# A change to a kernel

A Trainium2 kernel in Tile. Each change is traced through the code before it is run; then its result is given, and at the end why.

## The inputs

From the reference program:

~~~python
kernel_name = 'mk_perceiver_d2_seqx_r2_5f44da'
~~~

The reference program's inputs, by name, type and shape:

~~~text
x: float32 [1, 256, 512]
ctx_1024: float32 [1, 25088, 512]
L0_xattn_W: float32 [512, 1024]
L0_xattn_b: float32 [512]
L0_attn_Wqkv: float32 [1536, 512]
L0_attn_bqkv: float32 [1536]
L0_attn_Wo: float32 [512, 512]
L0_attn_bo: float32 [512]
L0_ffn_gate_w: float32 [16, 512]
L0_ffn_gate_bias: float32 [16]
L0_ffn_w1: float32 [16, 384, 512]
L0_ffn_w2: float32 [16, 512, 384]
L0_ffn_w3: float32 [16, 384, 512]
L0_ffn_ws1: float32 [384, 512]
L0_ffn_ws2: float32 [512, 384]
L0_ffn_ws3: float32 [384, 512]
L1_xattn_Wq: float32 [512, 512]
L1_xattn_bq: float32 [512]
L1_xattn_Wk: float32 [512, 512]
L1_xattn_bk: float32 [512]
L1_xattn_Wv: float32 [512, 512]
L1_xattn_bv: float32 [512]
L1_xattn_Wo: float32 [512, 512]
L1_xattn_bo: float32 [512]
L1_attn_w_qkv: float32 [512, 1536]
L1_attn_b_qkv: float32 [1536]
L1_attn_w_o: float32 [512, 512]
L1_attn_b_o: float32 [512]
L1_ffn_gate_w: float32 [512, 8]
L1_ffn_gate_b: float32 [8]
L1_ffn_w1: float32 [8, 512, 2048]
L1_ffn_b1: float32 [8, 2048]
L1_ffn_w2: float32 [8, 2048, 512]
L1_ffn_b2: float32 [8, 512]
L1_ffn_ln_g: float32 [512]
L1_ffn_ln_b: float32 [512]
~~~

## The kernel

This version passes the check below. Parts that the changes do not touch are left out, as marked.

~~~python
import math
from contextlib import ExitStack
import concourse.bass as bass
import concourse.tile as tile
from concourse import mybir
from concourse.masks import make_identity
from concourse._compat import with_exitstack
F32 = mybir.dt.float32
AF = mybir.ActivationFunctionType
ALU = mybir.AluOpType
AX = mybir.AxisListType
PSUM = bass.MemoryType.PSUM
P = 128
D = 512
NT = 256
T = NT // P
DC = D // P
H = 16
HD = D // H
Q = H // 4
JC = 512
SUB = JC // P
NPRE = 9
LN_EPS = 1e-5
SCALE = 1.0 / math.sqrt(HD)
HB = D // 2
(R_L0X_B, R_L0A_BV, R_L0A_BO, R_L1X_BV, R_L1X_BO, R_L1A_BV, R_L1A_BO, R_LN_G, R_LN_B) = range(9)
C_L0A_BQ, C_L0A_BK, C_L1X_BQ, C_L1X_BK, C_L1A_BQ, C_L1A_BK = range(6)
NCOLS = 6
# ... lines 30 to 37 left out
):
    nc = tc.nc
    NCH = ctx_d.shape[0]
    NE0 = l0e_d.shape[0] - 1
    I0 = 384
    IC0 = I0 // P
    NE1, NHF = l1e_d.shape[0], l1e_d.shape[1]
    FH = l1b1_d.shape[2] // NHF * P
    FC = FH // P
    const = ctx.enter_context(tc.tile_pool(name="const", bufs=1))
    work = ctx.enter_context(tc.tile_pool(name="work", bufs=2))
    small = ctx.enter_context(tc.tile_pool(name="small", bufs=4))
    psum = ctx.enter_context(tc.tile_pool(name="psum", bufs=2, space=PSUM))
    ring = [f"b{k}" for k in range(6)]
    def take(what, shape=None):
        home = ring.pop(0)
        return psum.tile(shape or [P, 512], F32, tag=home, name=f"ps_{what}", bufs=1), home
    def give(home):
        ring.append(home)
    def ps_mm(shape=None):
        tile, home = take("mm", shape)
        give(home)
        return tile
    ps_sc = ps_mm
    def ps_ac(shape=None):
        return psum.tile(shape or [P, 512], F32, tag="ac", name="ps_ac", bufs=2)
    ctp_scope = ExitStack()
    ctp = ctp_scope.enter_context(tc.tile_pool(name="ctp", bufs=3, side="right"))
    ctx_scope = ExitStack()
    kvp = ctx_scope.enter_context(tc.tile_pool(name="kvp", bufs=3, side="right"))
    dram = ctx_scope.enter_context(
        tc.tile_pool(name="dram", bufs=1, space=bass.MemoryType.DRAM)
    )
    early_scope = ExitStack()
    early = early_scope.enter_context(tc.tile_pool(name="early", bufs=2, side="right"))
    l0_scope = ExitStack()
    l0 = l0_scope.enter_context(tc.tile_pool(name="l0", bufs=1))
    x = const.tile([P, T, D], F32, name="x")
    rows = {}
    def load_rows(pool, first, last):
        part = pool.tile([P, last + 1 - first, D], F32, name=f"rows{first}")
        nc.gpsimd.dma_start(out=part, in_=rows_d[first : last + 1].partition_broadcast(P))
        for k in range(first, last + 1):
            rows[k] = part[:, k - first, :]
    load_rows(kvp, R_L1X_BV, R_L1X_BO)
    grow = const.tile([P, NE0 + NE1], F32, name="grow")
    nc.gpsimd.dma_start(out=grow, in_=gate_rows_d.partition_broadcast(P))
    cols = const.tile([P, NCOLS, DC], F32, name="cols")
    nc.gpsimd.dma_start(out=cols, in_=cols_d)
    l0g_w = const.tile([P, DC, NE0], F32, name="l0g_w")
    nc.gpsimd.dma_start(out=l0g_w, in_=l0g_w_d)
    l1g_w = const.tile([P, DC, NE1], F32, name="l1g_w")
    nc.gpsimd.dma_start(out=l1g_w, in_=l1g_w_d)
    eps = const.tile([P, 1], F32, name="eps")
    nc.vector.memset(eps, LN_EPS)
    ident, low, ones, iota = (
        const.tile([P, P], F32, name=n) for n in ("ident", "low", "ones", "iota")
    )
    tri = const.tile([P, NE0, NE0], F32, name="tri")
    band = const.tile([P, 2 * P], F32, name="band")
# ... lines 98 to 119 left out
        def __lshift__(self, ins):
            tc.keep_in_program_order(ins)
    queue = InOrder()
    def norm_stats(src):
        st = small.tile([P, 6], F32, tag="bn_st", name="bn_st")
        nc.vector.bn_stats(out=st, in_=src)
        mv = small.tile([P, 2], F32, tag="bn_mv", name="bn_mv")
        nc.vector.bn_aggr(out=mv, in_=st)
        sd = small.tile([P, 1], F32, tag="bn_sd", name="bn_sd")
        nc.scalar.activation(sd, mv[:, 1:2], AF.Sqrt, bias=eps)
        rs = small.tile([P, 1], F32, tag="bn_rs", name="bn_rs")
        nc.vector.reciprocal(rs, sd)
        return mv[:, 0:1], rs
    def norm_T(roll=0, fill=None, untransposed=None, then=None):
        xT = work.tile([P, DC, NT], F32, tag="xT", name="xT", bufs=1)
        for t in range(T):
            mean, rs = norm_stats(x[:, t, :])
            xn = work.tile([P, D], F32, tag="xn", name="xn")
# ... lines 138 to 153 left out
    def add_row(row):
        for t in range(T):
            nc.vector.tensor_add(x[:, t, :], x[:, t, :], rows[row])
# ... lines 157 to 169 left out
    def project_out(oT, w):
        for t in range(T):
            ps = ps_mm()
            for dc in range(DC):
                queue << nc.tensor.matmul(
                    ps, oT[:, dc, t * P : (t + 1) * P], w[:, dc, :],
                    start=dc == 0, stop=dc == DC - 1,
                )
            nc.vector.tensor_add(x[:, t, :], x[:, t, :], ps)
    def self_attention(xT, wo, col_q, row_v, row_o, blocks, load_qkv, fill):
        with tc.tile_pool(name="sa", bufs=1) as sa:
            v = sa.tile([P, T, D], F32, name="v_sa")
            oT = sa.tile([P, DC, NT], F32, name="oT")
            qT = sa.tile([P, DC, NT], F32, name="qT_sa")
            kT = sa.tile([P, DC, NT], F32, name="kT_sa")
            with tc.tile_pool(name="saw", bufs=1) as saw:
# ... lines 186 to 198 left out
            with tc.tile_pool(name="sas", bufs=2) as sas:
# ... lines 200 to 202 left out
    def attention_blocks(sas, qT, kT, v, oT, blocks, fill):
        def weights(t, qp):
# ... lines 205 to 217 left out
            e = sas.tile([P, 4, 2, nk], F32, tag="e_sa", name="e_sa", padded_shape=[P, 4, 2, 256])
            nm = small.tile([P, 4, 2], F32, tag="nm_sa", name="nm_sa")
            sm = small.tile([P, 4, 2], F32, tag="sm_sa", name="sm_sa")
            for r in range(4):
                s = sas.tile([P, 2, nk], F32, tag="s_sa", name="s_sa", padded_shape=[P, 2, 256])
# ... lines 223 to 231 left out
            rc = small.tile([P, 4, 2], F32, tag="rc_sa", name="rc_sa")
# ... lines 233 to 238 left out
        def attend(t, qp, e):
            keys, _ = blocks[t]
            pT = sas.tile([P, 4, 2, 2, P], F32, tag="pT", name="pT", bufs=1)
# ... lines 242 to 260 left out
        pending = None
# ... lines 262 to 270 left out
    def window_attention(xT, wqkv, wo, col_q, row_v, row_o):
        wq, wk, wv = wqkv
        HT = P // 2
        with tc.tile_pool(name="wa", bufs=1) as wa, tc.tile_pool(name="was", bufs=2) as was:
            v, v_swapped = (wa.tile([P, T, D], F32, name=n) for n in ("v_wa", "v_swapped"))
            qT, kT, oT = (wa.tile([P, DC, NT], F32, name=n) for n in ("qT_wa", "kT_wa", "oT_wa"))
# ... lines 277 to 291 left out
            def weights(qp):
# ... lines 293 to 304 left out
                e = was.tile([P, 4, 2 * T, HT], F32, tag="e_wa", name="e_wa")
                nm, sm, rc = (was.tile([P, 4, 2 * T], F32, tag=n, name=n) for n in ("nm_wa", "sm_wa", "rc_wa"))
# ... lines 307 to 319 left out
            def transposed(e):
                pT = was.tile([P, 4, T, P], F32, tag="pT_wa", name="pT_wa")
# ... lines 322 to 378 left out
    def rank_of(pool, vals, shape):
        n = shape[-1]
        pairs = [*shape, n]
        if len(shape) == 2:
            other, own, earlier = vals.unsqueeze(1), vals.unsqueeze(2), tri[:, :n, :n]
        else:
            other, own, earlier = vals.unsqueeze(2), vals.unsqueeze(3), tri[:, :n, :n].unsqueeze(1)
        gt = pool.tile(pairs, F32, tag=f"gt{n}", name="gt", bufs=1)
        eq = pool.tile(pairs, F32, tag=f"eq{n}", name="eq", bufs=1)
        nc.vector.tensor_tensor(eq, other.to_broadcast(pairs), own.to_broadcast(pairs), ALU.is_equal)
        nc.vector.tensor_tensor(gt, other.to_broadcast(pairs), own.to_broadcast(pairs), ALU.is_gt)
        nc.vector.tensor_mul(eq, eq, earlier.to_broadcast(pairs))
        nc.vector.tensor_add(gt, gt, eq)
        rank = pool.tile(shape, F32, name="rank", bufs=1)
        nc.vector.tensor_reduce(rank, gt, AX.X, ALU.add)
        return rank
    def places_of(pool, chosen, n):
        ps = ps_mm([P, 2, T, n])
        for k, w in enumerate((low, ones)):
            queue << nc.tensor.matmul(ps[:, k], w, chosen, start=True, stop=True)
        count = pool.tile([P, 2, T, n], F32, name="count", bufs=1)
        nc.vector.tensor_copy(count, ps)
        place, total = count[:, 0], pool.tile([P, n], F32, name="total", bufs=1)
        assert T == 2
        nc.vector.tensor_add(total, count[:, 1, 0, :], count[:, 1, 1, :])
        nc.vector.tensor_add(place[:, 1, :], place[:, 1, :], count[:, 1, 0, :])
        return place, total
    def logits(w, n):
        ps = ps_mm([P, T, n])
        def make(xT, t):
            for dc in range(DC):
                queue << nc.tensor.matmul(
                    ps[:, t, :], xT[:, dc, t * P : (t + 1) * P], w[:, dc, :],
                    start=dc == 0, stop=dc == DC - 1,
                )
        return ps, make
    def quarter(t, i, j):
        return t[:, 2 * i : 2 * i + 2, HB * j : HB * (j + 1)]
    whole = [kvp.tile([P, DC, D], F32, name=f"whole{k}", bufs=1) for k in range(2)]
    sums = [kvp.tile([P, 4, 2, HB], F32, name=f"sums{k}", bufs=1) for k in range(2)]
    W_A11, W_A12, W_A22, W_S1, W_S2, W_S3, W_S4 = range(7)
    def weight(k, a):
        if a >= W_S1:
            return sums[k][:, a - W_S1]
        return quarter(whole[k], int(a == W_A12 or a == W_A22), int(a == W_A22))
    def load_weights(k, matrix, ct=None, c=None):
        for j in range(2):
            half = slice(2 * j, 2 * j + 2)
            nc.sync.dma_start(out=whole[k][:, half, :], in_=l1x_w_d[:, matrix, half, :])
            if ct is not None:
                nc.sync.dma_start(out=ct[:, half, :], in_=ctx_d[c][:, half, :])
        a21 = quarter(whole[k], 0, 1)
        nc.vector.tensor_add(weight(k, W_S1), a21, weight(k, W_A22))
        nc.vector.tensor_sub(weight(k, W_S2), weight(k, W_S1), weight(k, W_A11))
        nc.vector.tensor_sub(weight(k, W_S3), weight(k, W_A11), a21)
        nc.vector.tensor_sub(weight(k, W_S4), weight(k, W_A12), weight(k, W_S2))
    def key_bias(i):
        return cols[:, C_L1X_BK, 2 * i : 2 * i + 2].unsqueeze(2).to_broadcast([P, 2, HB])
    def value_bias(i):
        return rows[R_L1X_BV][:, HB * i : HB * (i + 1)].unsqueeze(1).to_broadcast([P, 2, HB])
    dbk = kvp.tile([P, 2], F32, name="dbk", bufs=1)
    nc.vector.tensor_sub(dbk, cols[:, C_L1X_BK, 2:4], cols[:, C_L1X_BK, 0:2])
    dbv = kvp.tile([P, HB], F32, name="dbv", bufs=1)
    nc.vector.tensor_sub(dbv, rows[R_L1X_BV][:, HB:], rows[R_L1X_BV][:, :HB])
    def chunk_sums(ct):
        ts = ctp.tile([P, 4, 2, HB], F32, tag="ts", name="ts", bufs=2)
        def steps():
            b11, b12, b21, b22 = (quarter(ct, i, j) for i in range(2) for j in range(2))
            for k, (a, b) in enumerate(((b12, b11), (b22, ts[:, 0]), (b22, b12), (ts[:, 1], b21))):
                queue << nc.gpsimd.tensor_sub(ts[:, k], a, b)
                yield
        return ts, steps()
    def full(ps, fixed, moving, start, stop):
        queue << nc.tensor.matmul(ps, fixed, moving, start=start, stop=stop)
    def narrow(ps, fixed, moving, start, stop):
        for r in range(4):
            part = slice(32 * r, 32 * r + 32)
            queue << nc.tensor.matmul(
                ps[part], fixed[:, part], moving, start=start, stop=stop, skip_group_check=True
            )
    def seven(ct, ts, out, is_key, times_of):
        def times(a, b):
            ps, home = take("kv", [P, 2, HB])
            w = weight(0 if is_key else 1, a)
            fixed, moving = (w, b) if is_key else (b, w)
            for m in range(2):
                for d in range(2):
                    times_of(ps[:, m, :], fixed[:, d, m * P : (m + 1) * P], moving[:, d, :], d == 0, d == 1)
            return ps, home
        def c(i, j):
            return quarter(out, i, j) if is_key else quarter(out, j, i)
# ... lines 470 to 489 left out
    csum = const.tile([P, DC, NCH], F32, name="csum")
    kv_d = [dram.tile([2, P, DC * JC], F32, name=f"kv{c}") for c in range(NPRE)]
    summed = set()
    def chunk_sum(c, ct):
        if c in summed:
            return
        summed.add(c)
        for dc in range(DC):
            junk = early.tile([P, JC], F32, tag="junk", name="junk")
            nc.scalar.activation(junk, ct[:, dc, :], AF.Identity, accum_out=csum[:, dc, c : c + 1])
    def load_sum(c):
        if c % 5 in (1, 3):
            ct = early.tile([P, DC, JC], F32, tag="cs", name="cs")
        else:
            ct = ctp.tile([P, DC, JC], F32, tag="ct", name="ct")
        nc.sync.dma_start(out=ct, in_=ctx_d[c])
        chunk_sum(c, ct)
    def early_load(c):
        if c + 1 < FIRST:
            ct = early.tile([P, DC, JC], F32, tag="ck", name="ck")
        else:
            ct = ctp.tile([P, DC, JC], F32, tag="ct", name="ct")
        if c == 0:
            load_weights(0, 1, ct, c)
        else:
            nc.sync.dma_start(out=ct, in_=ctx_d[c])
        chunk_sum(c, ct)
        loaded[c] = ct, *chunk_sums(ct)
    loaded = {}
    def early_chunk(c):
        ct, ts, steps = loaded[c]
        for _ in steps:
            pass
        kT = kvp.tile([P, DC, JC], F32, tag="kT", name="kT", bufs=2)
        for part in range(2):
            if part == 0:
                out = kvp.tile([P, DC, JC], F32, tag="kT", name="kT", bufs=2)
            else:
                out = kvp.tile([P, SUB, D], F32, tag="v", name="v", bufs=2)
# ... lines 529 to 536 left out
    def store():
        for to, out in unstored:
            queue << nc.gpsimd.dma_start(out=to, in_=out)
        unstored.clear()
    FIRST = 7
# ... lines 542 to 548 left out
    l0w = l0a_scope.enter_context(tc.tile_pool(name="l0w", bufs=1))
    l0a_wo = l0w.tile([P, DC, D], F32, name="l0a_wo")
    l0xw_scope = ExitStack()
    l0xw = l0xw_scope.enter_context(tc.tile_pool(name="l0xw", bufs=1))
    l0x_w = l0xw.tile([P, 2 * DC, D], F32, name="l0x_w")
# ... lines 554 to 561 left out
        for _ in units:
# ... lines 563 to 571 left out
    def early_rest():
        yield from early_chunk(FIRST - 1)
        for c in range(FIRST, NPRE):
            if c + 1 < NPRE:
                early_load(c + 1)
            yield from early_chunk(c)
    unmade = early_rest()
    def early_fill(n):
        for _ in range(2 * n):
            next(unmade, 0)
    for _ in range(9):
        next(unmade)
    add_row(R_L0X_B)
    for t in range(T):
        ps = ps_mm()
# ... lines 587 to 590 left out
        nc.vector.tensor_add(x[:, t, :], x[:, t, :], ps)
    nc.sync.dma_start(out=l0a_wo, in_=l0a_wo_d)
    cmean = const.tile([P, DC], F32, name="cmean")
    nc.vector.tensor_reduce(cmean, csum, AX.X, ALU.add)
    nc.vector.tensor_scalar(cmean, cmean, 1.0 / (NCH * JC), None, ALU.mult)
    cmean_b = work.tile([P, D], F32, tag="tmp", name="cmean_b").rearrange("p (c j) -> p c j", c=DC)
    nc.vector.tensor_copy(cmean_b, cmean.unsqueeze(2).to_broadcast([P, DC, P]))
    ps = ps_mm()
    for k in range(DC):
        queue << nc.tensor.matmul(ps, cmean_b[:, k, :], l0x_w[:, DC + k, :], start=k == 0, stop=k == DC - 1)
# ... lines 601 to 603 left out
    def l0a_qkv(pool):
        w = pool.tile([P, DC, 3 * D], F32, name="l0a_wqkv")
        nc.sync.dma_start(out=w, in_=l0a_wqkv_d)
        return [w[:, :, k * D : (k + 1) * D] for k in range(3)]
    self_attention(
        lambda: norm_T(fill=early_fill), l0a_wo, C_L0A_BQ, R_L0A_BV, R_L0A_BO,
        [([0], band[:, P:]), ([0, 1], band)], l0a_qkv, fill=early_fill,
    )
# ... lines 612 to 614 left out
    moe0 = moe_scope.enter_context(tc.tile_pool(name="moe0", bufs=2))
    ps = ps_mm([P, P])
    queue << nc.tensor.matmul(ps, ones, low, start=True, stop=True)
    nc.vector.tensor_copy(iota, ps)
    NDENSE = (4 * NT) // (P + 1)
    NSPARSE = NE0 - NDENSE
    xns = []
    TE = [P, T, NE0]
    ps, make = logits(l0g_w, NE0)
    xT = norm_T(fill=early_fill, untransposed=xns)
    for t in range(T):
        make(xT, t)
    def mini(shape, name, dtype=F32):
        return moe0.tile(shape, dtype, name=name, bufs=1)
    def expert_weights(which):
        w13 = moe0.tile([P, 2, DC, I0], F32, tag="we0", name="we0", bufs=3)
        w2 = ctp.tile([P, DC, JC], F32, tag="ct", name="we0o")[:, :IC0, :]
        a = 2 * DC * I0
        for to, part in ((w13.rearrange("p k c i -> p (k c i)"), slice(a)), (w2.rearrange("p i h -> p (i h)"), slice(a, None))):
            if isinstance(which, int):
                nc.sync.dma_start(out=to, in_=l0e_d[which, :, part])
            else:
                nc.sync.dma_start(
                    out=to, in_=l0e_d[bass.ds(which, 1), :, part].rearrange("a p w -> p (a w)")
                )
        return w13[:, 0], w13[:, 1], w2
    def hidden(weights):
        w1, w3, w2 = weights
        hT = moe0.tile([P, IC0, NT], F32, tag="hT0", name="hT0")
        for ic in range(IC0):
            gu = ps_sc([P, 2, NT])
            for k, wk in enumerate((w1, w3)):
                for dc in range(DC):
                    queue << nc.tensor.matmul(
                        gu[:, k, :], wk[:, dc, ic * P : (ic + 1) * P], xT[:, dc, :],
                        start=dc == 0, stop=dc == DC - 1,
                    )
            sg = moe0.tile([P, IC0 * P], F32, tag="sg", name="sg")
            nc.scalar.activation(sg[:, :NT], gu[:, 0, :], AF.Silu)
            nc.vector.tensor_mul(hT[:, ic, :], sg[:, :NT], gu[:, 1, :])
        return hT, w2
    def add_outputs(hT, w2, gates):
        for t in range(T):
            ps = ps_ac()
            for ic in range(IC0):
                queue << nc.tensor.matmul(
                    ps, hT[:, ic, t * P : (t + 1) * P], w2[:, ic, :],
                    start=ic == 0, stop=ic == IC0 - 1,
                )
            if gates is not None:
                nc.vector.scalar_tensor_tensor(
                    x[:, t, :], ps, gates[:, t, :], x[:, t, :], ALU.mult, ALU.add
                )
            else:
                nc.vector.tensor_add(x[:, t, :], x[:, t, :], ps)
    shared_weights = expert_weights(NE0)
    score, sb = mini(TE, "score"), mini(TE, "sb")
    nc.scalar.activation(score, ps, AF.Sigmoid)
    nc.vector.tensor_add(sb, score, grow[:, :NE0].unsqueeze(1).to_broadcast(TE))
    g = sb.rearrange("p t (g e) -> p (t g) e", g=4)
    pair = mini([P, T * 4, 6], "pair")
    nc.vector.tensor_add(pair[:, :, 0:3], g[:, :, 0:3], g[:, :, 1:4])
    nc.vector.tensor_add(pair[:, :, 3:5], g[:, :, 0:2], g[:, :, 2:4])
    nc.vector.tensor_add(pair[:, :, 5:6], g[:, :, 0:1], g[:, :, 3:4])
    gs = mini([P, T, 4], "gs")
    nc.vector.tensor_reduce(gs.rearrange("p t g -> p (t g)"), pair, AX.X, ALU.max)
    gm, below = mini([P, T, 4], "gm"), mini([P, T, 4], "below")
    nc.vector.tensor_scalar(gm, rank_of(moe0, gs, [P, T, 4]), 2.0, None, ALU.is_lt)
    nc.vector.tensor_scalar(below, gm, 1.0, 1e30, ALU.subtract, ALU.mult)
    m = mini(TE, "msk")
    m3 = m.rearrange("p t (g e) -> p (t g) e", g=4)
    by_group = [P, T * 4, 4]
    nc.vector.tensor_mul(m3, g, gm.rearrange("p t g -> p (t g)").unsqueeze(2).to_broadcast(by_group))
    nc.vector.tensor_add(m3, m3, below.rearrange("p t g -> p (t g)").unsqueeze(2).to_broadcast(by_group))
    sel = mini(TE, "sel")
    nc.vector.tensor_scalar(sel, rank_of(moe0, m, TE), 4.0, None, ALU.is_lt)
    early_fill(2)
    expert_i = mini([1, NE0], "expert_i", mybir.dt.int32)
    gates, place1 = mini(TE, "gates"), mini([P, T, NSPARSE], "place1")
    def slots():
        places, counts = places_of(moe0, sel, NE0)
        EE = [P, NE0, NE0]
        order = rank_of(moe0, counts, [P, NE0])
        there = mini(EE, "there")
        nc.vector.tensor_tensor(
            there, order.unsqueeze(1).to_broadcast(EE), iota[:, :NE0].unsqueeze(2).to_broadcast(EE), ALU.is_equal
        )
        number, expert = mini([1, NE0, NE0], "number"), mini([1, NE0], "expert")
        nc.vector.tensor_mul(number, there[0:1], iota[0:1, :NE0].unsqueeze(1).to_broadcast([1, NE0, NE0]))
        nc.vector.tensor_reduce(expert, number, AX.X, ALU.add)
        nc.vector.tensor_copy(expert_i, expert)
        w, den = mini(TE, "w0"), mini([P, T], "den")
        nc.vector.tensor_mul(w, score, sel)
        nc.vector.tensor_reduce(den, w, AX.X, ALU.add)
        nc.vector.tensor_scalar(den, den, 1e-20, None, ALU.add)
        nc.vector.reciprocal(den, den)
        nc.vector.scalar_tensor_tensor(
            w, w, 2.5, den.unsqueeze(2).to_broadcast(TE), ALU.mult, ALU.mult
        )
        chosen1 = mini(TE, "chosen1")
        nc.vector.scalar_tensor_tensor(chosen1, places, 1.0, sel, ALU.add, ALU.mult)
        picked = moe0.tile([P, T, NE0, NE0], F32, tag=f"gt{NE0}", name="picked", bufs=1)
        for to, of, first in ((gates, w, 0), (place1, chosen1, NDENSE)):
            shape = [P, T, NE0 - first, NE0]
            nc.vector.tensor_mul(
                picked[:, :, first:, :], of.unsqueeze(2).to_broadcast(shape),
                there[:, first:, :].unsqueeze(1).to_broadcast(shape),
            )
            nc.vector.tensor_reduce(to, picked[:, :, first:, :], AX.X, ALU.add)
        nc.vector.tensor_scalar(place1, place1, -1.0, None, ALU.add)
    slots()
    early_fill(NPRE * 7)
    store()
    pending = [*hidden(shared_weights), None]
    def slot_weights(s):
        e = nc.values_load(
            expert_i[0:1, s : s + 1], engines=(mybir.EngineType.SP,), min_val=0, max_val=NE0 - 1,
            skip_runtime_bounds_check_because="the sum over a row of zeros with a single one, times the index",
        )
        return expert_weights(e)
    def gathered(s):
        g, gw = (moe0.tile([P, T, P], F32, tag=n, name=n) for n in ("g0", "gw0"))
        for t in range(T):
            at = place1[:, t, s - NDENSE : s - NDENSE + 1]
            nc.vector.tensor_scalar(g[:, t, :], iota, at, None, ALU.is_equal)
            nc.vector.tensor_scalar(gw[:, t, :], iota, at, gates[:, t, s : s + 1], ALU.is_equal, ALU.mult)
        ps = ps_mm([P, DC, P])
        for dc in range(DC):
            for t in range(T):
                queue << nc.tensor.matmul(
                    ps[:, dc, :], xns[t][:, dc * P : (dc + 1) * P], g[:, t, :],
                    start=t == 0, stop=t == T - 1,
                )
        xg = moe0.tile([P, DC, P], F32, tag="xg0", name="xg0")
        nc.vector.tensor_copy(xg, ps)
        tp = ps_mm([P, T, P])
        for t in range(T):
            queue << nc.tensor.transpose(tp[:, t, :], gw[:, t, :], ident)
        to = moe0.tile([P, T, P], F32, tag="to0", name="to0")
        nc.scalar.copy(to, tp)
        return xg, to
    def hidden_of(xg, weights):
        w1, w3, w2 = weights
        halves_ = []
        for wk in (w1, w3):
            ps = ps_mm([P, IC0, P])
            for ic in range(IC0):
                for dc in range(DC):
                    queue << nc.tensor.matmul(
                        ps[:, ic, :], wk[:, dc, ic * P : (ic + 1) * P], xg[:, dc, :],
                        start=dc == 0, stop=dc == DC - 1,
                    )
            halves_.append(ps)
        sg = moe0.tile([P, IC0 * P], F32, tag="sg", name="sg")
        nc.scalar.activation(sg, halves_[0].rearrange("p i j -> p (i j)"), AF.Silu)
        hT = moe0.tile([P, IC0, NT], F32, tag="hT0", name="hT0")[:, :, :P]
        nc.vector.tensor_mul(hT, sg.rearrange("p (i j) -> p i j", i=IC0), halves_[1])
        return hT, w2
    y = None
    def scatter(to, o, first, last):
        for t in range(T):
            queue << nc.tensor.matmul(
                y[t], to[:, t, :], o, start=first, stop=last, skip_group_check=True
            )
    for s in range(NDENSE):
        h = hidden(slot_weights(s))
        if s == NDENSE - 1:
            xg, to = gathered(NDENSE)
        add_outputs(*pending)
        pending = [*h, gates[:, :, s : s + 1]]
    finished, now = [], None
    for s in range(NDENSE, NE0):
        h = hidden_of(xg, slot_weights(s))
        following = gathered(s + 1) if s + 1 < NE0 else (None, None)
        def outputs(hT, w2, to):
            out = ps_mm()
            for ic in range(IC0):
                queue << nc.tensor.matmul(
                    out, hT[:, ic, :], w2[:, ic, :], start=ic == 0, stop=ic == IC0 - 1
                )
            o = moe0.tile([P, D], F32, tag="o0", name="o0")
            nc.vector.tensor_copy(o, out)
            finished.append((to, o))
        if now is None:
            add_outputs(*pending)
            y = [ps_ac() for _ in range(T)]
        else:
            if finished:
                scatter(*finished.pop(0), s == NDENSE + 2, False)
            outputs(*now)
        now = (*h, to)
        xg, to = following
    outputs(*now)
    scatter(*finished.pop(0), False, False)
    scatter(*finished.pop(0), False, True)
    for t in range(T):
        nc.vector.tensor_add(x[:, t, :], x[:, t, :], y[t])
    moe_scope.close()
    with tc.tile_pool(name="xa", bufs=2) as xa:
        e_like = xa.tile([P, H // 2, NT], F32, tag="e", name="wq", bufs=4)
        wq = e_like.rearrange("p a b -> p (a b)").rearrange("p (c d) -> p c d", c=DC)
        nc.sync.dma_start(out=wq, in_=l1x_w_d[:, 0])
        late = list(range(NPRE, NCH))
        sequence, n = [], 0
        for k in range(NCH):
            if n * NCH <= k * NPRE and n < NPRE:
                sequence.append(n)
                n += 1
            else:
                sequence.append(late[k - n])
        cts, kTs, vs_of = {}, {}, {}
        homes = {("kT", k): None for k in range(2)} | {("kTp", 0): None}
        def key_tile(c):
            home = next(h for h in homes if homes[h] is None)
            homes[home] = c
            if home[0] == "kT":
                kTs[c] = kvp.tile([P, DC, JC], F32, tag="kT", name="kT", bufs=2)
            else:
                kTs[c] = xa.tile([P, DC, JC], F32, tag="kTp", name="kTp", bufs=1)
        def finished(c):
            homes[next(h for h in homes if homes[h] == c)] = None
        made = set()
        def load(k):
            if k < len(late):
                cts[k] = ctp.tile([P, DC, JC], F32, tag="ct", name="ct")
                nc.sync.dma_start(out=cts[k], in_=ctx_d[late[k]])
        def values_by_block(c, ct, v):
            for s in range(SUB):
                for j in range(2):
                    half = slice(HB * j, HB * (j + 1))
                    ps, home = take("kv", [P, HB])
                    for d in range(DC):
# ... lines 847 to 854 left out
        def projections():
# ... lines 856 to 860 left out
            for k, c in enumerate(late):
# ... lines 862 to 870 left out
                v = kvp.tile([P, SUB, D], F32, tag="v", name="v", bufs=2)
# ... lines 872 to 890 left out
        def fill(upto):
            nonlocal done
            while done < min(upto, total):
                for _ in range(groups[done]):
                    next(stream)
                done += 1
        fill(5)
        qT = xa.tile([P, DC, NT], F32, name="qT", bufs=1)
# ... lines 899 to 901 left out
        def restore(c):
            key_tile(c)
            nc.sync.dma_start(out=kTs[c].rearrange("p c j -> p (c j)"), in_=kv_d[c][0])
            vp = xa.tile([P, SUB, D], F32, tag="vp", name="vp", bufs=1)
            nc.sync.dma_start(out=vp.rearrange("p s d -> p (s d)"), in_=kv_d[c][1])
            for s in range(SUB):
                vs_of[c, s] = vp[:, s, :]
        def scores(c, s, qp, e, nm, sm, between, finally_):
# ... lines 910 to 934 left out
            return homes_of[2:]
        def attend(first, last, qp, es, v):
            for i in range(2):
                for r in range(4):
                    h = 4 * (2 * qp + i) + r
                    queue << nc.tensor.matmul(
                        acc[qp][32 * r : 32 * r + 32, i, :],
                        v[:, h * HD : (h + 1) * HD], es[qp][:, 4 * i + r, :],
                        start=first and i == 0, stop=last, skip_group_check=True,
                    )
        def inverse(sm):
            rc = small.tile([P, H], F32, tag="rc", name="rc")
            queue << nc.vector.reciprocal(rc, sm.rearrange("p q r -> p (q r)"))
            return rc
        def scaled(c, s, rc, engines=(nc.gpsimd,)):
            vs = xa.tile([P, D], F32, tag="vs", name="vs", bufs=3)
            n = H // len(engines)
            for k, engine in enumerate(engines):
                heads = slice(k * n, (k + 1) * n)
                queue << engine.tensor_mul(
                    vs.rearrange("p (h d) -> p h d", h=H)[:, heads],
                    vs_of[c, s].rearrange("p (h d) -> p h d", h=H)[:, heads],
                    rc[:, heads].unsqueeze(2).to_broadcast([P, n, HD]),
                )
            return vs
        halves_of = NCH * SUB * 2
        due = [(0, done), (halves_of, total)]
        for at, c in enumerate(sequence):
# ... lines 963 to 969 left out
        plan, at = [done], due[0]
        while at[0] < halves_of:
            slope, to = max(((d[1] - at[1]) / (d[0] - at[0]), d) for d in due if d[0] > at[0])
            plan += [math.ceil(at[1] + slope * k) for k in range(1, to[0] - at[0] + 1)]
            at = to
        pending, n, waiting = None, 0, []
        restore(sequence[0])
        for c, following in zip(sequence, [*sequence[1:], None]):
            for s in range(SUB):
# ... lines 979 to 981 left out
                nm = small.tile([P, Q, 4], F32, tag="nm", name="nm")
                sm = small.tile([P, Q, 4], F32, tag="sm", name="sm")
                es = []
                for qp in range(2):
                    e = xa.tile([P, H // 2, NT], F32, tag="e", name="e", bufs=4)
                    es.append(e)
                    def finally_():
                        if qp == 0 and pending is not None:
                            pc, ps, psm = pending[2]
                            pending[1][1] = scaled(pc, ps, inverse(psm))
                    def between():
                        if done < plan[n + 1] and groups[done] == 1:
                            fill(done + 1)
# ... lines 995 to 1001 left out
                    while waiting:
                        attend(*waiting.pop())
                    if pending is not None:
                        waiting.append((*pending[0], qp, *pending[1]))
                pending = ((n == 2, n == halves_of), [es, None], [c, s, sm])
            finished(c)
        pc, ps, psm = pending[2]
        pending[1][1] = scaled(pc, ps, inverse(psm), engines=(nc.vector, nc.gpsimd))
        attend(*waiting.pop())
        for qp in range(2):
            attend(*pending[0], qp, *pending[1])
        def weights_there(tag, source):
            w = ctp.tile([P, DC, JC], F32, tag="ct", name="wct") if tag == "ct" else (
                ctp.tile([P, 4, 2, HB], F32, tag="ts", name="wts", bufs=2)
                .rearrange("p a b c -> p (a b c)").rearrange("p (a b) -> p a b", a=DC)
            )
            nc.sync.dma_start(out=w, in_=source)
            return w
# ... lines 1020 to 1022 left out
        oT = xa.tile([P, DC, NT], F32, tag="oT", name="oT", bufs=1)
# ... lines 1024 to 1027 left out
    late_pool = ctx.enter_context(tc.tile_pool(name="late", bufs=1))
    load_rows(late_pool, R_L1A_BV, R_LN_B)
    l1b2 = late_pool.tile([NE1, D], F32, name="l1b2")
    nc.gpsimd.dma_start(out=l1b2, in_=l1b2_d)
    slot = late_pool.tile([P, P], F32, name="slot")
    ps = ps_mm([P, P])
# ... lines 1034 to 1036 left out
    ffn = ffn_scope.enter_context(tc.tile_pool(name="ffn", bufs=2))
# ... lines 1038 to 1040 left out
    ep = experts.enter_context(tc.tile_pool(name="experts", bufs=2))
    xns = []
    ps, make = logits(l1g_w, NE1)
    xT = norm_T(untransposed=xns, then=make)
    y = [ps_ac() for _ in range(T)]
    def mini(shape, name, dtype=F32):
        return ep.tile(shape, dtype, name=name, bufs=1)
    TE = [P, T, NE1]
# ... lines 1049 to 1053 left out
    NI = NE1 + (2 * NT - NE1) // P
    places, counts = places_of(ep, keep, NE1)
# ... lines 1056 to 1059 left out
    EE = [P, NE1, NE1]
    ahead2, before = mini(EE, "ahead2"), mini([P, NE1], "before")
# ... lines 1062 to 1065 left out
    IE = [1, NI, NE1]
    ended, expert = mini(IE, "ended"), mini([1, NI + 1], "expert")
# ... lines 1068 to 1074 left out
    expert_i = mini([1, NI + 1], "expert_i", mybir.dt.int32)
    nc.vector.tensor_copy(expert_i, expert)
    loaded = {}
    def load(item):
# ... lines 1079 to 1082 left out
        b1 = ffn.tile([P, NHF * FC], F32, tag="b1", name="b1")
        parts = []
        for hf in range(NHF):
            wt = ffn.tile([P, DC * FH + FC * D], F32, tag="we1", name="we1", bufs=4)
# ... lines 1087 to 1095 left out
    nc.vector.tensor_reduce(nm, lg, AX.X, ALU.max, negate=True)
# ... lines 1097 to 1103 left out
    KTE = [P, 2, T, NE1]
    of, both = mini(KTE, "of"), mini([P, 2, 2, T], "both")
# ... lines 1106 to 1110 left out
    def gathered(item):
        at = ep.tile([P, 2, T], F32, tag="at", name="at")
        nc.vector.tensor_scalar(at, both[:, 0], float(-item * P), None, ALU.add)
        g = ep.tile([P, T, P], F32, tag="g", name="g")
        for t in range(T):
            nc.vector.tensor_scalar(g[:, t, :], iota, at[:, 0, t : t + 1], None, ALU.is_equal)
            nc.vector.scalar_tensor_tensor(
                g[:, t, :], iota, at[:, 1, t : t + 1], g[:, t, :], ALU.is_equal, ALU.add
            )
        ps = ps_mm([P, DC, P])
        for dc in range(DC):
            for t in range(T):
                queue << nc.tensor.matmul(
                    ps[:, dc, :], xns[t][:, dc * P : (dc + 1) * P], g[:, t, :],
                    start=t == 0, stop=t == T - 1,
                )
        xg = ep.tile([P, DC, P], F32, tag="xg", name="xg")
        nc.vector.tensor_copy(xg, ps)
        return xg
    rows_of = mini([P, 2, 2, T, P], "rows_of")
    def weights_and_rows():
# ... lines 1132 to 1140 left out
        for t in range(T):
            tp = ps_mm([NE1, P])
            queue << nc.tensor.transpose(tp, pr[:, t, :], ident)
            prT = ep.tile([NE1, P], F32, tag="prT", name="prT")
            nc.vector.tensor_copy(prT, tp)
            queue << nc.tensor.matmul(y[t], prT, l1b2, start=True, stop=False, skip_group_check=True)
        for k in range(2):
            diag = ep.tile([P, 2, T, P], F32, tag="diag", name="diag")
# ... lines 1149 to 1154 left out
    def scatter(item, o, last):
        s = ep.tile([P, 2, T, P], F32, tag="s", name="s")
        for j in range(2):
            nc.vector.scalar_tensor_tensor(
                s[:, j], rows_of[:, 0, j], slot[:, item : item + 1], rows_of[:, 1, j],
                ALU.is_equal, ALU.mult,
            )
        nc.vector.tensor_add(s[:, 0], s[:, 0], s[:, 1])
        for t in range(T):
            queue << nc.tensor.matmul(
                y[t], s[:, 0, t, :], o, start=False, stop=last, skip_group_check=True
            )
    def run_items(which, final):
        pending, finished, out, home = None, None, None, None
        def outputs():
            nonlocal finished, out, home
            item, hf, hT, wt = pending
            if hf == 0:
                out, home = take("out")
            w2 = wt[:, DC * FH :].rearrange("p (f h) -> p f h", h=D)
            for fc in range(FC):
                queue << nc.tensor.matmul(
                    out, hT[:, fc, :], w2[:, fc, :],
                    start=hf == fc == 0, stop=hf == NHF - 1 and fc == FC - 1,
                )
            if hf == NHF - 1:
                o = ep.tile([P, D], F32, tag="o", name="o")
                nc.vector.tensor_copy(o, out)
                give(home)
                finished = item, o
        xg = gathered(which[0])
        for item in which:
# ... lines 1187 to 1189 left out
            for hf, wt in enumerate(parts):
# ... lines 1191 to 1198 left out
                hT = ep.tile([P, FC, P], F32, tag="hT1", name="hT1")
# ... lines 1200 to 1220 left out
        skip_runtime_bounds_check_because="the number of items, bounded by its definition",
# ... lines 1222 to 1226 left out
    for t in range(T):
        mean, rs = norm_stats(y[t])
        yn = work.tile([P, D], F32, tag="xn", name="yn")
# ... lines 1230 to 1234 left out
def _by_partition(w):
    k, n = w.shape
    return w.reshape(k // P, P, n).transpose(1, 0, 2)
# ... lines 1238 to 1257 left out
    def packed(parts):
        return np.concatenate([_by_partition(w).reshape(P, -1) for w in parts], axis=1)
# ... lines 1260 to 1266 left out
    w1, w2 = i["L1_ffn_w1"], i["L1_ffn_w2"]
# ... lines 1268 to 1278 left out
def kernel(**inputs):
# ... lines 1280 to 1286 left out
    for name, a in _layout({k: _np.asarray(v) for k, v in inputs.items()}).items():
        arrays[f"in_{name}_dram"] = a
        args.append(nc.dram_tensor(f"in_{name}_dram", a.shape, _mybir.dt.from_np(a.dtype), kind="ExternalInput").ap())
    args.append(nc.dram_tensor("out_0_dram", (NT, D), F32, kind="ExternalOutput").ap())
# ... lines 1291 to 1295 left out
~~~

## The check

Each version is built for the chip and then run in the instruction-level simulator with its race detector on. The run must end, and the outputs must be finite and agree with the reference within bounds. A version can fail by a data race, a semaphore race, a deadlock, NaN or inf, wrong values, a read of memory that it has not written, or a refusal by the build. The simulator fills memory that was never written with NaN and refuses most reads of bytes that still belong to an earlier tile. Tile gives a tile its slot at its first write; tiles of one tag take their slots in the order in which the code first writes them, while other ready work may be reordered; a deadlock over slots is found when the kernel is built.

## Change 1, to the kernel above

~~~diff
--- before.py
+++ after.py
@@ -618,6 +618,7 @@
     nc.vector.tensor_copy(iota, ps)
     NDENSE = (4 * NT) // (P + 1)
     NSPARSE = NE0 - NDENSE
+    SMALL = 4 * 32 // 4
     xns = []
     TE = [P, T, NE0]
     ps, make = logits(l0g_w, NE0)
@@ -653,8 +654,8 @@
             nc.scalar.activation(sg[:, :NT], gu[:, 0, :], AF.Silu)
             nc.vector.tensor_mul(hT[:, ic, :], sg[:, :NT], gu[:, 1, :])
         return hT, w2
-    def add_outputs(hT, w2, gates):
-        for t in range(T):
+    def add_outputs(hT, w2, gates, tiles=range(T)):
+        for t in tiles:
             ps = ps_ac()
             for ic in range(IC0):
                 queue << nc.tensor.matmul(
@@ -689,7 +690,7 @@
     sel = mini(TE, "sel")
     nc.vector.tensor_scalar(sel, rank_of(moe0, m, TE), 4.0, None, ALU.is_lt)
     early_fill(2)
-    expert_i = mini([1, NE0], "expert_i", mybir.dt.int32)
+    expert_i = mini([1, NE0 + 1], "expert_i", mybir.dt.int32)
     gates, place1 = mini(TE, "gates"), mini([P, T, NSPARSE], "place1")
     def slots():
         places, counts = places_of(moe0, sel, NE0)
@@ -699,9 +700,12 @@
         nc.vector.tensor_tensor(
             there, order.unsqueeze(1).to_broadcast(EE), iota[:, :NE0].unsqueeze(2).to_broadcast(EE), ALU.is_equal
         )
-        number, expert = mini([1, NE0, NE0], "number"), mini([1, NE0], "expert")
+        number, expert = mini([1, NE0, NE0], "number"), mini([1, NE0 + 1], "expert")
         nc.vector.tensor_mul(number, there[0:1], iota[0:1, :NE0].unsqueeze(1).to_broadcast([1, NE0, NE0]))
-        nc.vector.tensor_reduce(expert, number, AX.X, ALU.add)
+        nc.vector.tensor_reduce(expert[:, :NE0], number, AX.X, ALU.add)
+        ninth = mini([1, NE0], "ninth")
+        nc.vector.tensor_mul(ninth, there[0:1, NDENSE + 1, :], counts[0:1])
+        nc.vector.tensor_reduce(expert[:, NE0:], ninth, AX.X, ALU.add)
         nc.vector.tensor_copy(expert_i, expert)
         w, den = mini(TE, "w0"), mini([P, T], "den")
         nc.vector.tensor_mul(w, score, sel)
@@ -726,18 +730,14 @@
     early_fill(NPRE * 7)
     store()
     pending = [*hidden(shared_weights), None]
-    def slot_weights(s):
-        e = nc.values_load(
+    def slot_number(s):
+        return nc.values_load(
             expert_i[0:1, s : s + 1], engines=(mybir.EngineType.SP,), min_val=0, max_val=NE0 - 1,
             skip_runtime_bounds_check_because="the sum over a row of zeros with a single one, times the index",
         )
-        return expert_weights(e)
-    def gathered(s):
-        g, gw = (moe0.tile([P, T, P], F32, tag=n, name=n) for n in ("g0", "gw0"))
-        for t in range(T):
-            at = place1[:, t, s - NDENSE : s - NDENSE + 1]
-            nc.vector.tensor_scalar(g[:, t, :], iota, at, None, ALU.is_equal)
-            nc.vector.tensor_scalar(gw[:, t, :], iota, at, gates[:, t, s : s + 1], ALU.is_equal, ALU.mult)
+    def slot_weights(s):
+        return expert_weights(slot_number(s))
+    def gather(g, gw):
         ps = ps_mm([P, DC, P])
         for dc in range(DC):
             for t in range(T):
@@ -753,6 +753,113 @@
         to = moe0.tile([P, T, P], F32, tag="to0", name="to0")
         nc.scalar.copy(to, tp)
         return xg, to
+    def tables():
+        return (moe0.tile([P, T, P], F32, tag=n, name=n) for n in ("g0", "gw0"))
+    def gathered(s, first=0):
+        g, gw = tables()
+        at = place1[:, :, s - NDENSE]
+        if first:
+            at = small.tile([P, T], F32, tag="beyond", name="beyond", bufs=1)
+            nc.vector.tensor_scalar(at, place1[:, :, s - NDENSE], float(-first), None, ALU.add)
+        for t in range(T):
+            nc.vector.tensor_scalar(g[:, t, :], iota, at[:, t : t + 1], None, ALU.is_equal)
+            nc.vector.tensor_scalar(
+                gw[:, t, :], iota, at[:, t : t + 1], gates[:, t, s : s + 1], ALU.is_equal, ALU.mult
+            )
+        return gather(g, gw)
+    def gathered_group(s):
+        g, gw = tables()
+        shape = [P, 4, SMALL]
+        for t in range(T):
+            by_slot = [a.rearrange("p (s j) -> p s j", s=4) for a in (g[:, t, :], gw[:, t, :])]
+            nc.vector.tensor_tensor(
+                by_slot[0], iota[:, :SMALL].unsqueeze(1).to_broadcast(shape),
+                place1[:, t, s - NDENSE : s - NDENSE + 4].unsqueeze(2).to_broadcast(shape), ALU.is_equal,
+            )
+            nc.vector.tensor_mul(
+                by_slot[1], by_slot[0], gates[:, t, s : s + 4].unsqueeze(2).to_broadcast(shape)
+            )
+        return gather(g, gw)
+    def group_weights(s):
+        n = DC * I0
+        def where(tile):
+            return tile.rearrange("p a b -> p (a b)")[:, :n]
+        w1 = [where(kvp.tile([P, DC, JC], F32, tag="kT", name="we0k", bufs=2)) for _ in range(2)]
+        w1 += [where(kvp.tile([P, SUB, D], F32, tag="v", name="we0v", bufs=2)) for _ in range(2)]
+        w3 = [
+            where(ctp.tile([P, 4, 2, HB], F32, tag="ts", name="we0t", bufs=2).rearrange("p a b c -> p a (b c)"))
+            for _ in range(2)
+        ]
+        pairs = [
+            moe0.tile([P, 2, DC, I0], F32, tag="we0", name="we0", bufs=3).rearrange("p k c i -> p k (c i)")
+            for _ in range(3)
+        ]
+        w3 += [pairs[0][:, k] for k in range(2)]
+        w2 = [pairs[1 + k // 2][:, k % 2] for k in range(4)]
+        es = [slot_number(s + k) for k in range(4)]
+        for part, tiles in enumerate((w1, w3, w2)):
+            for to, e in zip(tiles, es):
+                nc.sync.dma_start(
+                    out=to, in_=l0e_d[bass.ds(e, 1), :, n * part : n * (part + 1)].rearrange("a p w -> p (a w)")
+                )
+        return (
+            [[w.rearrange("p (c i) -> p c i", c=DC) for w in ws] for ws in (w1, w3)],
+            [w.rearrange("p (i h) -> p i h", i=IC0) for w in w2],
+        )
+    def beside(ps, fixed, moving, start, stop):
+        for k in range(4):
+            part = slice(SMALL * k, SMALL * (k + 1))
+            queue << nc.tensor.matmul(
+                ps[part], fixed[:, part], moving(k), start=start, stop=stop, skip_group_check=True
+            )
+    def add_scattered(to, o):
+        for t in range(T):
+            ps = ps_mm()
+            queue << nc.tensor.matmul(ps, to[:, t, :], o, start=True, stop=True)
+            nc.vector.tensor_add(x[:, t, :], x[:, t, :], ps)
+    def group(s):
+        xg, to = gathered_group(s)
+        yield
+        (w1, w3), w2 = group_weights(s)
+        both = []
+        for w in (w1, w3):
+            ps = ps_mm([P, I0])
+            for dc in range(DC):
+                beside(ps, xg[:, dc, :], lambda k: w[k][:, dc, :], dc == 0, dc == DC - 1)
+            both.append(ps)
+        h = moe0.tile([P, D], F32, tag="o0", name="h0")[:, :I0]
+        nc.scalar.activation(h, both[0], AF.Silu)
+        nc.vector.tensor_mul(h, h, both[1])
+        yield
+        tp = ps_mm([P, IC0, P])
+        for ic in range(IC0):
+            queue << nc.tensor.transpose(tp[:, ic, :], h[:, ic * P : (ic + 1) * P], ident)
+        hT = moe0.tile([P, DC, P], F32, tag="xg0", name="hTg")[:, :IC0]
+        nc.vector.tensor_copy(hT, tp)
+        yield
+        ps = ps_mm()
+        for ic in range(IC0):
+            beside(ps, hT[:, ic, :], lambda k: w2[k][:, ic, :], ic == 0, ic == IC0 - 1)
+        o = moe0.tile([P, D], F32, tag="o0", name="o0")
+        nc.vector.tensor_copy(o, ps)
+        yield
+        add_scattered(to, o)
+    def outputs_of(hT, w2):
+        ps = ps_mm()
+        for ic in range(IC0):
+            queue << nc.tensor.matmul(ps, hT[:, ic, :], w2[:, ic, :], start=ic == 0, stop=ic == IC0 - 1)
+        o = moe0.tile([P, D], F32, tag="o0", name="o0")
+        nc.vector.tensor_copy(o, ps)
+        return o
+    def single(s, first=0):
+        xg, to = gathered(s, first)
+        yield
+        h = hidden_of(xg, slot_weights(s))
+        yield
+        yield
+        o = outputs_of(*h)
+        yield
+        add_scattered(to, o)
     def hidden_of(xg, weights):
         w1, w3, w2 = weights
         halves_ = []
@@ -770,45 +877,35 @@
         hT = moe0.tile([P, IC0, NT], F32, tag="hT0", name="hT0")[:, :, :P]
         nc.vector.tensor_mul(hT, sg.rearrange("p (i j) -> p i j", i=IC0), halves_[1])
         return hT, w2
-    y = None
-    def scatter(to, o, first, last):
-        for t in range(T):
-            queue << nc.tensor.matmul(
-                y[t], to[:, t, :], o, start=first, stop=last, skip_group_check=True
-            )
+    others = {1: group(NDENSE + 1), 3: group(NDENSE + 5), 5: single(NDENSE)}
+    last = None
     for s in range(NDENSE):
         h = hidden(slot_weights(s))
-        if s == NDENSE - 1:
-            xg, to = gathered(NDENSE)
-        add_outputs(*pending)
+        if last is not None:
+            next(last, None)
+            last = None
+        now = others.get(s)
+        if now is not None:
+            next(now)
+        add_outputs(*pending, tiles=range(1))
+        if now is not None:
+            next(now)
+        add_outputs(*pending, tiles=range(1, T))
+        if now is not None:
+            next(now)
+            last = now
+        if s + 1 in others:
+            next(others[s + 1])
         pending = [*h, gates[:, :, s : s + 1]]
-    finished, now = [], None
-    for s in range(NDENSE, NE0):
-        h = hidden_of(xg, slot_weights(s))
-        following = gathered(s + 1) if s + 1 < NE0 else (None, None)
-        def outputs(hT, w2, to):
-            out = ps_mm()
-            for ic in range(IC0):
-                queue << nc.tensor.matmul(
-                    out, hT[:, ic, :], w2[:, ic, :], start=ic == 0, stop=ic == IC0 - 1
-                )
-            o = moe0.tile([P, D], F32, tag="o0", name="o0")
-            nc.vector.tensor_copy(o, out)
-            finished.append((to, o))
-        if now is None:
-            add_outputs(*pending)
-            y = [ps_ac() for _ in range(T)]
-        else:
-            if finished:
-                scatter(*finished.pop(0), s == NDENSE + 2, False)
-            outputs(*now)
-        now = (*h, to)
-        xg, to = following
-    outputs(*now)
-    scatter(*finished.pop(0), False, False)
-    scatter(*finished.pop(0), False, True)
-    for t in range(T):
-        nc.vector.tensor_add(x[:, t, :], x[:, t, :], y[t])
+    add_outputs(*pending)
+    ninth = nc.values_load(
+        expert_i[0:1, NE0:], min_val=0, max_val=NT,
+        skip_runtime_bounds_check_because="a count of tokens",
+    )
+    with tc.If(ninth > SMALL):
+        for s in range(NDENSE + 1, NE0):
+            for _ in single(s, SMALL):
+                pass
     moe_scope.close()
     with tc.tile_pool(name="xa", bufs=2) as xa:
         e_like = xa.tile([P, H // 2, NT], F32, tag="e", name="wq", bufs=4)
~~~

### Trace

1. Hunks in order:
   - `SMALL = 32`.
   - `add_outputs` gains `tiles`.
   - `expert_i` and `expert` grow to `[1, NE0+1]`, and a new mini `ninth` of `[1, NE0]` is added.
   - `slot_weights` is split into `slot_number` plus `expert_weights`, and `gather` and `tables` are factored out.
   - `gathered(s, first)` adds tag `beyond` (bufs=1).
   - `gathered_group` writes g0 and gw0.
   - `group_weights` uses tags kT, v, ts and we0.
   - `beside` writes PSUM by quadrant, and `add_scattered` uses ps_mm banks.
   - The generators `group` and `single` use xg0, to0, o0 and hT0.
   - The sparse loop and `y`/`scatter` go. The dense loop interleaves the generators, and `tc.If(ninth > SMALL)` follows.

2. Constants. T=2. `g = sb.rearrange(... g=4)` with `pair` built from g[:, :, 0:4] gives 4 groups of 4, so NE0=16. NDENSE = 1024 // 129 = 7 and NSPARSE = 9. The groups cover slots 8..11 and 12..15, and the single covers slot 7. Every slot is covered once.

3. Do the router rows carry the right number? `there[0:1, 8, :]` is [1,16] and marks the expert of rank 8. Times `counts[0:1]` and summed, it gives the ninth largest count. `expert[:, :16]` and `expert[:, 16:]` are both written before `tensor_copy(expert_i, expert)`, so no unwritten column is read. The names are distinct minis.

4. Does the split by place lose tokens? `place1` is place or -1. The group compares `iota[:, :32]` with it, so places 0..31 match. If ninth > 32, `single(s, 32)` compares 0..127 with place-32. Earlier places and -1 turn negative and match nothing. The ninth count is at most 1024/9 = 113, so the highest shifted place is 80. If ninth <= 32, slots 8..15 all fit. Slot 7 holds at most 128, which one full table covers. Each token is added once.

5. Gather shapes. `place1[:, t, 1:5]` and `[5:9]` stay inside 9, and `gates[:, t, 8:12]` and `[12:16]` inside 16. Column 32k+j belongs to slot k in `g`, and `gw` is `g` times the gate. All four 32-column blocks of both tables are written. `place1[:, :, s-7]` is [P,T] and `at[:, t:t+1]` is a [P,1] fp32 scalar, which VectorE takes.

6. Weights. n = 4·384 = 1536. The stored row is w1 | w3 | w2 at 0, 1536 and 3072, since the old slices are `a = 2*DC*I0 = 3072` and then 3·512. The kT, v and ts tiles hold 2048 elements each, of which 1536 are used. Each `we0` pair holds two times 1536. Tiles: w1 uses 2 kT + 2 v, w3 uses 2 ts + pair0, and w2 uses pairs 1 and 2. Every element read by `[:, dc, :]` or `[:, ic, :]` is covered by a DMA.

7. Are the borrowed buffers free? `early_fill(NPRE * 7)` runs the early generator on, and `store()` issues the kT and v stores. Both are traced before the dense loop, so new writes to those tags follow older readers in code and Tile orders them. The bodies of `early_chunk` and its remaining parts are left out. Later users (`restore`, `chunk_sums`) are traced after. The persistent `whole` and `sums` tiles have their own tags and are untouched.

8. PSUM in `beside`: four M=32 matmuls write partitions 32k..32k+31 of one bank, each with start at dc=0. Does one start destroy another's partial sum? The Trainium skill's PSUM page says the first-matmul flag clears bits only in the bank times the quadrants written. Each k owns one quadrant, so the groups are independent. Width is 384 or 512 fp32, at most one bank. All use full K rows, so no two row tiles meet in a bank.

9. Operands of `group`: `tensor_mul(h, h, both[1])` has one PSUM input. `h` is [P,384] and fully written by Silu. Three fp32 transposes fill `tp[:, 0..2]`, each reading its own 128 columns; a later start clears bits and leaves the data. `hT` is [P,3,128], and `o` receives all 128 rows. `to` is [slot column, token], so `to.T @ o` is the gated scatter.

10. Generator counts. s=0 end: group(8) step 1. s=1: steps 2, 3, 4. s=2: `next(last, None)` runs `add_scattered`. s=2 end through s=4 do the same for group(12), s=4 end through s=6 for single(7). The slot 6 pending goes to the final `add_outputs`. `single` has a doubled yield, so it too has four yields. Nothing is left half run.

11. Slot cycles in `we0` (bufs=3) at s=1: shared, slot 0 and slot 1 precede, and their `hidden` reads are all traced before the pairs. The three pairs take those slots in turn. Slot 2 waits on group matmuls, which are ahead of it on TensorE. Tag ct at s=5 holds w2 of slots 4, 5 and 7, exactly 3. Slot 6 comes after slot 4's `add_outputs`.

12. hT0 has 2 buffers, yet at s=5 slot 4's (pending), slot 5's and slot 7's hT meet. Does this deadlock? Slot 7's `tensor_mul` into hT waits for both `add_outputs(*pending)` parts. Those matmuls need only hT of slot 4, its w2 and the `ac` banks, and none reads slot 7's hT. `outputs_of` is traced after both parts, thanks to the empty step. The `tensor_mul` is not passed through `queue`, so slot 4's vector additions may go ahead. The cycle is absent.

13. Then s=6: slot 6's hT needs a buffer while slot 5's is pending. Slot 7's is released by `outputs_of`. Even if it waited on slot 5's, three gu banks plus two `add_scattered` banks make 5 of the 6 ring banks, so TensorE reaches `add_outputs`. This closes as well.

14. Other tags. xg0 alternates xg and hT, o0 alternates h and o, and to0 has one live tile at a time; two buffers each suffice. Ring tiles are all read right after being written. `y` is next assigned from `ps_ac` before use.

15. The `If`. `xns`, `place1`, `gates`, `expert_i` and `x` are written before it. All dense work is traced before, so no tile inside waits on work after the block. `slot_number` is loaded on SP inside, where its DMAs are issued. `ninth` is loaded with the default engines, and the body uses PE, ACT, DVE and SP. How the builder treats `keep_in_program_order` across a branch is not shown, and the Trainium skill does not say.

16. Space grows by one [1,16] mini, one extra column in two minis, and an 8-byte `beyond`. That is small, and the total cannot be formed.

17. No printed line yields a fault. The riskiest access is the third hT0 tile at s=5, closed by the extra `yield` before `outputs_of`. Residual risk lies in the new branch and in left-out lines of `early_chunk`. The forecast is a pass.

Verdict before the run: it passes the check (chance of passing: 77 in 100).

### Result

The version passed the check. It also gave the right result on a Trainium2 chip.

## Why change 1 passed

A near version deadlocked:

~~~text
DeadlockException: Deadlock detected!
Tile we0_2307 (needed by I-2309, InstDMACopy from kernel.py::638) is waiting for a slot of tag 'we0' (without tag= or offset=, a tile's tag is its name) of pool 'moe0' (bufs=3); all of that tag's slots are held by we0_2255, we0_2256, we0_2257.
If the tiles on a line above must be live at the same time, raise bufs= for their tag or give some of them another tag.
  line 1389, in kernel: with _tile.TileContext(nc) as tc:
~~~

From that version to this one:

~~~diff
--- before.py
+++ after.py
@@ -819,7 +819,7 @@
             nc.vector.tensor_add(x[:, t, :], x[:, t, :], ps)
     def group(s):
-        (w1, w3), w2 = group_weights(s)
         xg, to = gathered_group(s)
         yield
+        (w1, w3), w2 = group_weights(s)
         both = []
         for w in (w1, w3):
@@ -853,8 +853,7 @@
         return o
     def single(s, first=0):
-        weights = slot_weights(s)
         xg, to = gathered(s, first)
         yield
-        h = hidden_of(xg, weights)
+        h = hidden_of(xg, slot_weights(s))
         yield
         yield
~~~

The easiest place to break is tag `we0` with `bufs=3`, because `group_weights` takes all three slots at once. Here `group(s)` yields after `xg, to = gathered_group(s)`, and only the second `next` reaches `(w1, w3), w2 = group_weights(s)`. At s=1 that comes after `h = hidden(slot_weights(s))`, so the three pairs take over slots whose earlier readers are already traced. Slot 2's weights then wait for group matmuls that stand ahead of it in the TensorE order kept by `queue <<`.

In the near version `group_weights` ran in the first `next`, at the end of s=0 through `next(others[s + 1])`. The message shows `we0_2255`, `we0_2256`, `we0_2257` holding every slot, three consecutive tiles that match `for _ in range(3)`. `we0_2307` waits; it is likely the dense tile of slot 1, written by the DMA in `expert_weights`. The pairs are freed by `beside` matmuls, which `queue` keeps behind slot 1's `hidden` matmuls, and those need the waiting tile.

The deciding rule comes from the message (three slots, all held) and the code (kept program order): when tiles hold every slot of a tag and `queue` keeps their readers and the next claimant's in program order, at least one of them must have its readers ahead of the next claimant's readers.

The trace in hindsight. The forecast was right. Step 11 decided it: "Slot 2 waits on group matmuls, which are ahead of it on TensorE"; step 10 supplied the yield order it needs. Recounted: 7 dense slots, 9 sparse; ninth count at most 113, highest shifted place 80; four yields in each generator; 5 of 6 ring banks in step 13; three w2 tiles in `ct` at s=5. Step 7 rested partly on the left-out body of `early_chunk`, and step 15 left the order across `tc.If` open. The pass settles that both build; whether the test's inputs take the branch is not shown. Step 16 could not form the space total; the build accepts it.

To carry over. When a generator that is interleaved with a loop claims every slot of a tag the loop also uses, find at which `next` it claims them, and check that its readers are issued ahead of the readers of the loop's next tile of that tag.
